# A change to a kernel

A Trainium2 kernel in raw Bass. Each change is traced through the code before it is run; then its result is given, and at the end why.

## The inputs

From the reference program:

~~~python
kernel_name = 'mk_conv_attn_hybrid_d2_conv_nhwc256_r4_418cd7'
~~~

The reference program's inputs, by name, type and shape:

~~~text
x: float32 [32, 56, 56, 64]
L0_conv_kernel: float32 [3, 3, 64, 64]
L1_attn_Wk: float32 [64, 64]
L1_attn_bk: float32 [64]
L1_attn_Wq: float32 [64, 64]
L1_attn_bq: float32 [64]
L1_attn_Wv: float32 [64, 64]
L1_attn_bv: float32 [64]
L1_attn_Wr: float32 [64, 64]
L1_attn_br: float32 [64]
L1_ffn_Wg: float32 [64, 8]
L1_ffn_bg: float32 [8]
L1_ffn_W1: float32 [8, 64, 256]
L1_ffn_b1: float32 [8, 256]
L1_ffn_W2: float32 [8, 256, 64]
L1_ffn_b2: float32 [8, 64]
~~~

## The kernel

This version passes the check below. Parts that the changes do not touch are left out, as marked.

~~~python
from contextlib import ExitStack
import concourse.bass as bass
from concourse import mybir
F32 = mybir.dt.float32
I32 = mybir.dt.int32
U32 = mybir.dt.uint32
ALU = mybir.AluOpType
ACT = mybir.ActivationFunctionType
AX = mybir.AxisListType
IMAGES, HW, C = 32, 56, 64
PAIRS = IMAGES // 2
TOKENS = HW * HW
# ... lines 13 to 15 left out
JB = J // NB
BL = JB * 64
ROWS = HW // NB
TQ, TR = 112, 28
LC = 112
# ... lines 21 to 26 left out
E, HID = 8, 256
# ... lines 28 to 31 left out
CLASSES = E * (E - 1) // 2
BLK = 512
BT = BLK // 128
RW = 132
COL_X, COL_W, COL_ID = C, 2 * C, 2 * C + 2
NOWHERE = 0xFFFFFF
OPENED = -(-2 * TOKENS // BLK)
NO_BLOCK = CLASSES + OPENED * PAIRS
FIRST_TURN = 5
PER_TURN = 12
HALF = BLK // 2
HALVES_MAX = ALL // HALF + CLASSES - 1
TURNS = PAIRS + 2
TAIL0 = PER_TURN * (TURNS - FIRST_TURN)
TAIL = -(-(HALVES_MAX - 2 * TAIL0) // 2)
# ... lines 47 to 50 left out
W2_AT = HID + 1
WW = W2_AT + 2 * (2 * C + 2)
UNIT = 128
assert SLOTS >= 2 * (TAIL0 + TAIL)
TAIL_RING, TAIL_W = 8, 6
assert PER_TURN % RING == 0
EARLY, QUEUED = 6, 2
def guaranteed(pairs):
    return -((CLASSES * (BLK - 1) - pairs * 2 * TOKENS) // BLK)
for turn_ in range(FIRST_TURN, TURNS):
    taken = PER_TURN * (turn_ - FIRST_TURN)
    assert guaranteed(turn_ - 2) >= taken + EARLY + LEAD
    assert guaranteed(turn_ - 1) >= taken + PER_TURN + LEAD
assert guaranteed(PAIRS - 1) >= TAIL0
ENDS, ENDED = PER_TURN - 2, PER_TURN - 1
GUESS = float(0x5f3759df - 0x400000 + 0x40000000)
SPAN = 160.56
BATCHES = tuple((b,) for b in range(NB))
CONV_BATCHES = tuple((b,) for b in range(CB))
GROUPS_OF_ROWS = tuple((i, k) for i in range(2) for k in range(NB))
# ... lines 71 to 220 stand in the diff
    steps = []
    for i in range(PER_TURN):
        for name, at in BLOCK_STEPS:
            if engine in at:
                steps.append((at[engine][i], len(steps), name, (i,), 0))
    for name, args, behind, at in STEPS:
        if engine in at:
            assert len(at[engine]) == len(args), name
# ... lines 229 to 233 left out
PRE_KINDS = ("tx", "gs", "cv", "yt", "k", "qv", "qb", "kt", "cx", "m", "out", "xg", "lg", "rt", "qt")
# ... lines 235 to 244 left out
assert all(max(behind for _, _, behind in PROGRAMS[e]) <= TURNS - PAIRS for e in PROGRAMS)
# ... lines 246 to 255 left out
def build_program(nc, x, conv, Wk, bk, Wq, bq, Wv, bv, Wr, br, Wg, bg, W1, b1, W2, b2, out):
    ctx = ExitStack()
    with ctx:
        def sb(name, shape, dt=F32):
            return ctx.enter_context(nc.sbuf_tensor(name, shape, dt))
        def sem(name):
            return ctx.enter_context(nc.semaphore(name))
        rows = nc.dram_tensor("rows", ((NO_BLOCK + 1) * BLK, RW), F32)
        w_of = nc.dram_tensor("w_of", (CLASSES * 128, WW), F32)
# ... lines 265 to 271 left out
        conv_y = sb("conv_y", [128, TOKENS])
# ... lines 273 to 295 left out
        queue = sb("queue", [2, SLOTS], I32)
# ... lines 297 to 302 left out
        y_sb = sb("y_sb", [128, 2, BLK])
        y_w = sb("y_w", [128, BT, 2, C])
        o_sb = sb("o_sb", [128, 2, BT, C])
        filler = sb("filler", [128, RW])
# ... lines 307 to 310 left out
        t_w1 = t_w[:, :, :, 0:W2_AT]
# ... lines 312 to 314 left out
        Wg2 = sb("Wg2", [128, 2, E])
        ident = sb("ident", [128, 128])
        before = sb("before", [128, 128])
# ... lines 318 to 324 left out
        bq_sb = sb("bq_sb", [LC, 128])
        mix_bv = sb("mix_bv", [128, 128])
        bkr = sb("bkr", [128, 3])
        bg_sb = sb("bg_sb", [128, E])
# ... lines 329 to 337 left out
        w1_raw = keys[:, 0:E * (HID + 1)].rearrange("p (e m) -> p e m", e=E)
        w2_raw = keys[:, 2056:2056 + E * (2 * C + 2)].rearrange("p (e m) -> p e m", e=E)
        w_raw = conv_y[:, 0:512].rearrange("p (w m) -> p w m", w=4)
        conv_raw = conv_y[:, 512:512 + 384].rearrange("p (w m) -> p w m", w=6)
        conv_abs = conv_y[:, 896:896 + 384].rearrange("p (w m) -> p w m", w=6)
        bv_mask = conv_y[:, 1280:1408]
        psum = ctx.enter_context(nc.psum_tensor("psum", [128, 8, 512], F32))
        HB0, PRE0, YB, TB = 0, 2, 6, 7
# ... lines 346 to 352 stand in the diff
                 "qmul_pool ctx_dve "
                 "xn_act loading gate_dve ids_pool gate_act sorting cleared first_cleared scattered0 scattered1 scattered2 scattered3 "
                 "scattered4 scattered5 scattered6 queue_end "
                 "rows_in0 rows_in1 rows_in2 rows_in3 rows_in4 rows_in5 "
# ... lines 357 to 360 left out
                 "t_w0 t_w1 t_w2 t_w3 t_w4 t_w5 t_w6 t_w7 t_x_full t_x_ready t_h_full t_h_ready t_y_half t_y_ready "
                 "t_o_full t_o_read t_o_step t_o_ready t_stored0 t_stored1")
# ... lines 363 to 418 left out
        def blocks_done(name, block, per=1, more=0):
# ... lines 420 to 450 left out
        def tail_done(name, k, per=1):
            return S[name], per * (k + 1)
        def tail_in(name, k, per):
            return S[f"{name}{k % TAIL_RING}"], per * (k // TAIL_RING + 1)
        def tail_stored(k):
            return S[f"t_stored{k % 2}"], 16 * BT * (k // 2 + 1)
        def turn_block(n):
            return (n - FIRST_TURN) * (PER_TURN // RING)
        block = ctx.enter_context(nc.Block())
        @block.sync
        def _(sp):
# ... lines 462 to 481 stand in the diff
                    load_tok(n)
                if name == "raw_free":
                    i, part = a
                    if i == 0 or not isinstance(n, int) or n + 1 < PAIRS:
# ... lines 486 to 491 stand in the diff
                else:
                    dst = rows[bass.ds(k * BLK, blocks * BLK), :]
                return dst.rearrange("(p t) w -> p t w", t=BT)
            def clear(k, cleared):
                sp.dma_start(block_rows(k, 1), block_rows(NO_BLOCK, 1)).then_inc(S[cleared], 16)
            def load_raw(n, i, part):
                src = xp[row(n), i]
                if not isinstance(n, int):
                    src = src.rearrange("o m -> (o m)")
                r = slice(16 * part, min(16 * part + 16, TR))
                body = src.rearrange("(q r c) -> q r c", q=TQ, r=TR)
                loaded = S[f"raw_loaded{i}{part}"]
                sp.dma_start(raw[0:TQ, r, 64:128], body[:, r]).then_inc(loaded, 16)
                sp.dma_start(raw[2:TQ, r, 0:64], body[0:TQ - 2, r]).then_inc(loaded, 16)
            def load_tok(n):
                src = xp[row(n)]
                if not isinstance(n, int):
                    src = src.rearrange("o i m -> (o i) m")
                src = src.rearrange("i (p j c) -> (i p) j c", p=64, c=C)
                sp.dma_start(x_tok[:, :, :], src).then_inc(S["x_loaded"], 16)
            def load_rows(k, count, tokens, w, rows_in, w_in):
                first = sp.value_load(queue[0:1, k:k + 1], min_val=0, max_val=NO_BLOCK * BLK)
                src = rows[bass.ds(first, count), :].rearrange("(p t) w -> p t w", t=count // 128)
                sp.dma_start(tokens, src).then_inc(rows_in, 16)
                of = sp.value_load(queue[1:2, k:k + 1], min_val=0, max_val=(CLASSES - 1) * UNIT)
                sp.dma_start(w, w_of[bass.ds(of, 128), :]).then_inc(w_in, 16)
            def load_block(q4, r):
                load_rows(2 * (q4 * RING + r), BLK, xb[:, r, :, :], wb[:, r, :], S[f"rows_in{r}"], S[f"w_in{r}"])
            def begin():
                sp.wait_ge(S["tables_stored"], 16 * TABLE_STORES)
# ... lines 522 to 525 left out
            def blk(name, q4, i, n, slot):
# ... lines 527 to 538 left out
                if not (isinstance(q4, int) and q4 == 0 and i < RING - LEAD):
                    sp.wait_ge(*ring_done("o_stored", block_at(q4, i + LEAD - RING), 2, 16 * BT))
# ... lines 541 to 552 left out
            def tail(k):
                if TAIL_W <= k + 4 < TAIL:
                    sp.wait_ge(*tail_done("t_y_ready", k + 4 - TAIL_W))
# ... lines 556 to 560 left out
            def end():
                sp.wait_ge(*ring_done("o_stored", LAST, 2, 16 * BT))
                sp.wait_ge(*ring_done("o_stored", block_at(LAST[0], LAST[1] - 1), 2, 16 * BT))
                sp.wait_ge(*tail_stored(TAIL - 2))
                sp.wait_ge(*tail_stored(TAIL - 1))
            turns("sp", sp, pre, blk, begin, last, tail, end)
        @block.gpsimd
        def _(pool):
            count = 0
            def const(ins):
                nonlocal count
                count += 1
                ins.then_inc(S["consts_pool"], 1)
                pool.wait_ge(S["consts_pool"], count)
# ... lines 575 to 606 left out
            def pre(n, name, *a):
                if name == "qn":
# ... lines 609 to 611 left out
                    pool.tensor_tensor(q, q, q_sum[:, b % 2, :].unsqueeze(2).to_broadcast(
                        [LC, CH * 16, GROUPS]), ALU.mult).then_inc(S["qmul_pool"], 1)
# ... lines 614 to 618 left out
                elif name == "sorted":
# ... lines 620 to 622 left out
                    pool.wait_ge(S["first_cleared"], 16 * (CLASSES + 1))
                    pool.wait_ge(*at("cleared", n, 16 * OPENED))
# ... lines 625 to 639 left out
            def tail(k):
                if k >= 3:
                    pool.wait_ge(*tail_done("t_o_ready", k - 3))
# ... lines 643 to 645 left out
            def blk(name, q4, i, n, slot):
                if name == "b_sc" and not (isinstance(q4, int) and q4 == 0 and i == 0):
                    scatter_out(*block_at(q4, i - 1))
# ... lines 649 to 693 stand in the diff
                    act.wait_ge(*at("centred_dve", n, k + 1))
                    act.wait_ge(*at("var_dve", n, k))
                    js = slice(JB * b, JB * b + JB)
                    act.activation(ln_sq[:, :, :], (xc if layer == 0 else xn2)[:, js, :], ACT.Square) \
                        .then_inc(S["ln_act"], 1)
                elif name == "norm":
                    act.wait_ge(*at("gn_dve", n, 19))
                    r = a[0]
                    for i in range(2):
                        scale, shift = gn[:, 14 + i:15 + i], gn[:, 16 + i:17 + i]
                        for h in ((slice(0, 128),) if r > 0 else (slice(64, 128), slice(0, 64))):
                            part = xpad[h, i, 14 * r + int(r == 0 and h.start == 0):14 * r + 14, 1:1 + HW]
                            ins = act.activation(part, part, ACT.Identity, bias=shift[h, :], scale=scale[h, :])
                    ins.then_inc(S["norm_act"], 1)
                elif name == "qv":
# ... lines 709 to 712 left out
                    act.copy(VT[0:LC, c0:c0 + 2, :], part[:, :, 1, :]).then_inc(S["v_act"], 1)
# ... lines 714 to 722 left out
                elif name == "tx":
                    i, grp = a
                    src = bank_of(n, name, *a)
# ... lines 726 to 728 left out
                    dst = xpad[:, i, 0:HW, 1:1 + HW].rearrange("p r (h q) -> p r h q", h=2)[:, :, :, 4 * grp:4 * grp + 4]
                    act.copy(dst, src[:, 0:448].rearrange("p (k r h) -> p r h k", k=4, h=2)) \
                        .then_inc(pre_free(n, fill), 1)
                elif name == "cv":
                    b = a[0]
                    src = bank_of(n, name, b)
# ... lines 735 to 740 left out
                elif name == "qb":
# ... lines 742 to 744 left out
                    src = bank_of(n, name, b)
                    act.copy(Q[:, b % 2, :], src[:, 0:BL]).then_inc(pre_free(n, fill), 1)
# ... lines 747 to 771 left out
            def gelu(q4, i, q):
                for e in range(2):
# ... lines 774 to 777 left out
                    act.activation(h_sb[:, e, q, :], psum[:, HB0 + e, :], ACT.Gelu,
                                   bias=w2b[:, i, e, 2 * C + q:2 * C + q + 1]).then_inc(S["h_ready"], 1)
            def evacuate(q4, i):
                act.wait_ge(*blocks_done("y_full", (q4, i), 1, 1))
                act.wait_ge(*blocks_done("yt_full", block_at(q4, i - 2), 1, 1))
                act.activation(y_sb[:, i % 2, :], psum[:, YB, :], ACT.Identity,
                               bias=w1b[:, i, HID:HID + 1]).then_inc(S["y_free"], 1)
            def turned(q4, i):
# ... lines 786 to 788 left out
                act.copy(xts[C:128, i % 2, :], psum[COL_X:COL_W, TB, :]).then_inc(S["xt_free"], 1)
# ... lines 790 to 796 left out
            def gelu_tail(k, q):
# ... lines 798 to 800 left out
                if k >= 1:
                    act.wait_ge(S["t_y_half"], 2 * (k - 1) + q + 1)
                for v in range(2):
                    t = slice(HALF * v, HALF * v + HALF)
                    for e in range(2):
                        act.activation(h_sb[:, e, q, t], psum[:, HB0 + 2 * q + e, t], ACT.Gelu,
                                       bias=t_w2[:, k % TAIL_W, v, e, 2 * C + q:2 * C + q + 1]) \
                            .then_inc(S["t_h_ready"], 1)
            def tail_x(k):
                act.wait_ge(*tail_done("t_x_full", k))
                if k >= 2:
                    act.wait_ge(S["t_h_full"], 2 * (k - 2) + 2)
                act.copy(xts[0:C, k % 2, :], psum[COL_X:COL_W, T_IN, :])
                act.copy(xts[C:128, k % 2, :], psum[COL_X:COL_W, T_IN, :]).then_inc(S["t_x_ready"], 1)
            def tail(k):
                if k == 0:
                    tail_x(0)
                    tail_x(1)
# ... lines 819 to 833 stand in the diff
        @block.tensor
        def _(pe):
            pe.wait_ge(S["consts_pool"], POOL_CONSTS)
            def prepare_weights():
                pe.wait_ge(S["weights_loaded"], 16 * WEIGHT_LOADS)
                for w in range(4):
                    ins = pe.transpose(psum[:, 0, 128 * w:128 * w + 128], w_raw[:, w, :], ident[:, :])
                ins.then_inc(S["weights_t"], 1)
                pe.wait_ge(S["consts_dve"], DVE_CONSTS - 1)
                pe.matmul(psum[:, 0, 0:128], bv_mask, WT4[:, 3, :], start=True, stop=True).then_inc(S["weights_t"], 1)
                pe.wait_ge(S["consts_dve"], DVE_CONSTS)
# ... lines 845 to 851 stand in the diff
                if name == "tx":
                    i, grp = a
                    if grp in (0, 4):
                        pe.wait_ge(*at(f"raw_loaded{i}{grp // 4}", n, 32))
                    for r in range(4):
                        ins = pe.transpose(dst[:, TQ * r:TQ * r + TQ], raw[0:TQ, 4 * grp + r, :],
                                           ident[0:TQ, 0:TQ])
                elif name == "gs":
                    pe.wait_ge(*at("gn_dve", n, 4))
                    pe.matmul(dst[:, 0:4], pair_mean[:, :], gn[:, 0:4], start=True, stop=True)
                    ins = pe.matmul(dst[:, 4:8], pair_diff[:, :], gn[:, 0:4], start=True, stop=True)
# ... lines 863 to 997 left out
            def hidden_tail(k, q):
                if q == 0:
                    pe.wait_ge(*tail_in("t_w", k, 32))
                    pe.wait_ge(*tail_done("t_x_ready", k))
# ... lines 1002 to 1010 left out
            def outputs_tail(k, q):
                pe.wait_ge(S["t_h_ready"], 8 * k + 4 * q + 4)
                if q == 0 and k >= 2:
                    pe.wait_ge(*tail_done("t_y_ready", k - 2))
# ... lines 1015 to 1020 left out
                ins.then_inc(S["t_y_half"], 1)
            def in_tail(k):
                pe.wait_ge(*tail_in("t_rows", k, 32))
                if k >= 1:
                    pe.wait_ge(*tail_done("t_x_ready", k - 1))
# ... lines 1026 to 1028 left out
            def out_tail(k):
                pe.wait_ge(*tail_done("t_y_ready", k))
                if k >= 1:
                    pe.wait_ge(*tail_done("t_o_read", k - 1))
# ... lines 1033 to 1035 left out
                ins.then_inc(S["t_o_full"], 1)
# ... lines 1037 to 1060 left out
        def _(dve):
            count = 0
            def const(ins, hold=True):
                nonlocal count
                count += 1
                ins.then_inc(S["consts_dve"], 1)
                if hold:
                    dve.wait_ge(S["consts_dve"], count)
# ... lines 1069 to 1077 left out
            dve.wait_ge(S["consts_pool"], POOL_CONSTS)
            const(dve.tensor_scalar(cls[:, 0, :], class_row[:, :], 2.0, None, ALU.mult))
            def prepare_weights():
                dve.wait_ge(S["weights_loaded"], 16 * WEIGHT_LOADS)
# ... lines 1082 to 1087 left out
                dve.wait_ge(S["weights_t"], 1)
                const(dve.tensor_scalar(bv_mask, head_mask[:, :], bkr[:, 2:3], None, ALU.mult))
                const(dve.tensor_copy(WT4[:, :, :], psum[:, 0, :].rearrange("p (w m) -> p w m", w=4)))
                dve.wait_ge(S["weights_t"], 2)
# ... lines 1092 to 1100 left out
            def ln(n, name, layer, b=0):
                k = layer * NB + b
                js = slice(JB * b, JB * b + JB)
                src = x_tok[:, js, :]
                centred = (xc if layer == 0 else xn2)[:, js, :]
                sums, var, rstd, t = (lnv[:, layer, i, :] for i in range(4))
                if name == "ln_m":
                    for free in drained(n, ("yt", b) if layer == 0 else ("out", b)):
                        dve.wait_ge(*free)
                    dve.tensor_reduce(sums[:, js], src, AX.X, ALU.add).then_inc(S["mean_dve"], 1)
# ... lines 1111 to 1130 left out
            def gate(n, name):
# ... lines 1132 to 1225 left out
                elif name in ("queue_a", "last_q"):
                    within, first, other, of = (q_m[:, k, :, :] for k in range(4))
# ... lines 1228 to 1241 left out
                elif name in ("queue_b", "last_b"):
                    fill = ("qt", "end") if last else ("qt",)
                    dve.wait_ge(*filled(n, *fill))
                    src = bank_of(n, *fill)
                    if last or isinstance(n, int) and n == PAIRS - 1:
                        dve.wait_ge(*ring_done("w_in", LAST, RING, 16))
                    elif not isinstance(n, int) or n + 2 >= FIRST_TURN:
                        dve.wait_ge(*ring_done("w_in", block_at(turn_block(n + 2), QUEUED + LEAD - 1), RING, 16))
                    ins = dve.scalar_tensor_tensor(queue[:, :], src[0:2, 0:SLOTS], float(UNIT), queue[:, :],
                                                   ALU.mult, ALU.add)
                    if last:
                        ins.then_inc(S["queue_end"], 1)
                    else:
# ... lines 1255 to 1261 stand in the diff
                    return
                if name in GATE_AT:
                    if not (name == "queue_b" and isinstance(n, int) and n == PAIRS - 1):
                        gate(n, name)
                    return
                fill = (name,) + a
                if name == "stats":
                    i, k = a
                    for free in drained(n, *(("tx", i, grp) for grp in range(NB))):
# ... lines 1271 to 1287 left out
                elif name == "gs_end":
                    dve.wait_ge(*emptied(n, "gs"))
# ... lines 1290 to 1303 left out
                elif name == "yt":
# ... lines 1305 to 1309 left out
                    src = bank_of(n, name, b)[:, 0:BL].rearrange("p (j c) -> p j c", c=C)
                    dve.tensor_tensor(t, src, t, ALU.add).then_inc(pre_free(n, fill), 1)
                elif name == "k":
                    b = a[0]
                    if b == 0 and isinstance(n, int) and n == 0:
                        dve.wait_ge(S["tables_stored"], 16 * TABLE_STORES)
# ... lines 1316 to 1319 left out
                    src = bank_of(n, name, b)
                    dve.tensor_scalar(keys[:, BL * b:BL * b + BL], src[:, 0:BL], bkr[:, 0:1], None,
                                      ALU.add, ALU.max, accum_out=kst[:, b:b + 1]).then_inc(pre_free(n, fill), 1)
                elif name == "qv":
                    b, half = a
                    dve.wait_ge(*filled(n, name, b, half))
                    src = bank_of(n, name, b, half)
# ... lines 1327 to 1358 left out
                elif name == "cx":
                    b = a[0]
                    dve.wait_ge(*filled(n, name, b))
                    src = bank_of(n, name, b)[:, 0:C]
                    if b == 0:
                        dve.tensor_copy(ctx_s[:, :], src).then_inc(pre_free(n, fill), 1)
                    else:
                        dve.wait_ge(*emptied(n, name, b - 1))
                        dve.tensor_tensor(ctx_s[:, :], src, ctx_s[:, :], ALU.add).then_inc(pre_free(n, fill), 1)
# ... lines 1368 to 1373 left out
                elif name == "m":
                    dve.wait_ge(*filled(n, name))
                    src = bank_of(n, name)
# ... lines 1377 to 1379 left out
                elif name == "out":
                    b = a[0]
                    dve.wait_ge(*filled(n, name, b))
                    src = bank_of(n, name, b)[:, 0:BL].rearrange("p (j c) -> p j c", c=C)
# ... lines 1384 to 1386 left out
                elif name == "lg":
                    b = a[0]
                    dve.wait_ge(*filled(n, name, b))
                    src = bank_of(n, name, b)[:, 0:JB * E].rearrange("p (j e) -> p j e", e=E)
                    dve.tensor_tensor(lg[:, JB * b:JB * b + JB, :], src,
                                      bg_sb[:, :].unsqueeze(1).to_broadcast([128, JB, E]), ALU.add) \
                        .then_inc(pre_free(n, fill), 1)
            def combine(q4, i):
                dve.wait_ge(*blocks_done("yt_full", (q4, i), 1, 1))
                y = psum[:, TB, :].rearrange("p (t e c) -> p t e c", t=BT, e=2)
                w = xb[:, i, :, COL_W:COL_W + 2].unsqueeze(3).to_broadcast([128, BT, 2, C])
                if not (isinstance(q4, int) and q4 == 0 and i == 0):
# ... lines 1399 to 1401 left out
                dve.tensor_tensor(y_w[:, :, 0, :], y_w[:, :, 0, :], y_w[:, :, 1, :], ALU.add).then_inc(S["o_step"], 1)
                dve.wait_ge(*blocks_done("o_step", (q4, i), 1, 1))
                if not (isinstance(q4, int) and q4 == 0 and i < 2):
                    dve.wait_ge(*ring_done("o_stored", block_at(q4, i - 2), 2, 16 * BT))
# ... lines 1406 to 1411 stand in the diff
                row = t_xb[:, k % TAIL_RING, :, :]
                y = psum[:, T_OUT, :].rearrange("p (t e c) -> p t e c", t=BT, e=2)
                w = row[:, :, COL_W:COL_W + 2].unsqueeze(3).to_broadcast([128, BT, 2, C])
                dve.wait_ge(*tail_done("t_o_full", k))
                dve.wait_ge(*(tail_done("t_o_ready", k - 1) if k >= 1 else blocks_done("o_ready", LAST, 1, 1)))
                dve.tensor_tensor(y_w[:, :, :, :], y, w, ALU.mult).then_inc(S["t_o_read"], 1)
                dve.wait_ge(*tail_done("t_o_read", k))
                dve.tensor_tensor(y_w[:, :, 0, :], y_w[:, :, 0, :], y_w[:, :, 1, :], ALU.add).then_inc(S["t_o_step"], 1)
                dve.wait_ge(*tail_done("t_o_step", k))
                dve.wait_ge(*(tail_stored(k - 2) if k >= 2 else
                              ring_done("o_stored", block_at(LAST[0], LAST[1] + k - 1), 2, 16 * BT)))
                dve.tensor_tensor(o_sb[:, k % 2, :, :], y_w[:, :, 0, :], row[:, :, 0:C], ALU.add) \
                    .then_inc(S["t_o_ready"], 1)
            def blk(name, q4, i, n, slot):
                if isinstance(n, int) and n == TURNS - 1 and slot in (ENDS, ENDED):
                    for step in ("queue_b", "last_a", "last_q") if slot == ENDS else ("last_b",):
                        gate(PAIRS - 1, step)
                if name == "b_yt" and not (isinstance(q4, int) and q4 == 0 and i == 0):
                    combine(*block_at(q4, i - 1))
            def last():
# ... lines 1432 to 1438 stand in the diff
        'L1_attn_Wr', 'L1_attn_br', 'L1_ffn_Wg', 'L1_ffn_bg', 'L1_ffn_W1', 'L1_ffn_b1', 'L1_ffn_W2', 'L1_ffn_b2']
def kernel(**inputs):
    import numpy as np
    import concourse.bacc as bacc
# ... lines 1443 to 1454 left out
~~~

## The check

Each version is built for the chip and then run in the instruction-level simulator with its race detector on. The run must end, and the outputs must be finite and agree with the reference within bounds. A version can fail by a data race, a semaphore race, a deadlock, NaN or inf, wrong values, a read of memory that it has not written, or a refusal by the build. The simulator fills memory that was never written with NaN and refuses most reads of bytes that still belong to an earlier tile. The race detector takes semaphore waits and drains, with what follows from them, as order. Queue order serves between TensorE's matmuls and transposes, except in the row-tile case below; on another engine it does not order a compute instruction's write after an earlier compute instruction's read, whatever the distance. It also counts as data races, when nothing orders them, two engines on one PSUM bank and 32-partition quadrant, reads included; two matmuls from different row tiles of one tiling mode into one bank and quadrant; and two Pool instructions in which different Q7 cores both read or both write the same 16 partitions, the cores being counted from each operand's start partition. A wait on an engine's compute instruction covers its earlier compute instructions. Most reads of SBUF or PSUM bytes last written under another tensor's name are refused, padding included.

## Change 1, to the kernel above

~~~diff
--- before.py
+++ after.py
@@ -71,150 +71,150 @@
 HALVES = tuple((b, half) for b in range(NB) for half in range(2))
 STEPS = (
     ("clear", tuple((k,) for k in range(OPENED)), 0, dict(
-        sp=(0, 16.41, 16.83, 117.24, 120.68, 121.1, 121.52, 136.69, 137.11, 137.53, 137.95, 138.37, 138.79,))),
+        sp=(0, 0, 17.24, 118.4, 121.84, 122.26, 122.68, 126.97, 127.07, 130.43, 131.23, 131.54, 131.8,))),
     ("tx", GROUPS_OF_ROWS, 0, dict(
-        pe=(1.99, 6.42, 6.86, 9.46, 10.24, 14.45, 14.89, 19.06, 23.93, 25.61, 28.13, 30.48, 32.77, 33.21,),
-        act=(5.11, 7.06, 10.66, 11.16, 12.17, 15.49, 15.99, 27.34, 30.46, 30.95, 32.05, 32.54, 34.22, 35.54,))),
+        pe=(1.99, 6.42, 9.46, 9.62, 10.24, 10.34, 14.89, 23.93, 25.28, 25.61, 28.13, 31.41, 32.09, 33.21,),
+        act=(11.16, 11.28, 11.41, 12.17, 12.42, 13.82, 15.49, 27.34, 30.95, 32.05, 32.54, 34.07, 34.22, 35.54,))),
     ("raw_free", ((0, 0), (0, 1), (1, 0), (1, 1)), 0, dict(
-        sp=(10.1, 15.54, 16.43, 25.63,))),
+        sp=(15.52, 15.8, 15.93, 46.62,))),
     ("stats", tuple((i, k) for i in range(2) for k in range(4)), 0, dict(
         dve=(17.52, 25.99, 29.83, 34.98, 38.52, 42.94, 45.01, 46.91,))),
     ("gs", ((),), 0, dict(
-        pe=(47.95,),
-        act=(7.08,),
-        dve=(49.37,))),
+        pe=(48.03,),
+        act=(3.75,),
+        dve=(49.74,))),
     ("gs_end", ((),), 0, dict(
         dve=(49.82,))),
     ("norm", tuple((r,) for r in range(4)), 0, dict(
-        act=(52.88, 61.23, 77.88, 95.47,))),
+        act=(55.26, 61.23, 78.96, 96.55,))),
     ("cv", CONV_BATCHES, 0, dict(
         pe=(57.29, 62.98, 82.72, 94.73, 103.22, 107.54, 129.95, 137.06,),
-        act=(64.53, 68.79, 87.6, 105.73, 108.1, 114.92, 139.88, 150.85,))),
+        act=(64.53, 68.79, 87.6, 105.73, 108.1, 112.45, 142.5, 150.85,))),
     ("tok", ((),), 0, dict(
-        sp=(153.5,))),
+        sp=(140.16,))),
     ("yt", BATCHES, 0, dict(
-        pe=(151.55, 155.26, 156.93, 167.76, 171.99, 173.83, 178.45,),
-        dve=(164.87, 165.43, 170.04, 173.25, 175.93, 177.55, 180.86,))),
+        pe=(151.55, 155.26, 156.93, 167.76, 171.89, 173.73, 178.35,),
+        dve=(164.35, 165.43, 168.95, 169.94, 175.83, 177.45, 180.76,))),
     ("ln_m", tuple((0, b) for b in range(NB)), 1, dict(
-        dve=(8.41, 8.94, 13.76, 14.3, 16.45, 21.91, 22.45,))),
+        dve=(8.47, 9, 13.66, 14.2, 16.35, 21.81, 22.05,))),
     ("ln_x", tuple((0, b) for b in range(NB)), 1, dict(
-        dve=(10.02, 12.15, 14.84, 19.23, 20.84, 22.99, 23.53,))),
+        dve=(9.92, 12.05, 14.74, 19.13, 20.74, 22.89, 23.43,))),
     ("ln_sq", tuple((0, b) for b in range(NB)), 1, dict(
-        act=(11.65, 14.97, 16.58, 20.43, 22.7, 24.73, 26.82,))),
+        act=(11.55, 14.87, 16.48, 20.33, 22.6, 24.63, 26.72,))),
     ("ln_v", tuple((0, b) for b in range(NB)), 1, dict(
-        dve=(13.22, 15.91, 19.76, 21.38, 24.06, 25.46, 29.29,))),
+        dve=(13.12, 15.81, 19.66, 21.28, 23.96, 25.36, 29.19,))),
     ("ln_r", ((0,),), 1, dict(
-        dve=(30.45,))),
+        dve=(30.35,))),
     ("ln_c", tuple((0, b) for b in range(NB)), 1, dict(
-        dve=(33.36, 33.9, 34.44, 35.46, 41.5, 47.39, 48.83,))),
+        dve=(33.26, 33.8, 34.34, 35.36, 41.4, 47.6, 48.64,))),
     ("k", BATCHES, 1, dict(
-        pe=(34.78, 39.14, 39.64, 43.71, 46.28, 49.23, 49.84,),
-        dve=(37.95, 40.59, 42.03, 46, 48.29, 53.12, 53.65,))),
+        pe=(34.68, 39.04, 39.54, 43.61, 46.18, 49.44, 50.94,),
+        dve=(37.85, 40.49, 41.93, 45.9, 48.5, 53.33, 54.75,))),
     ("qv", HALVES, 1, dict(
-        pe=(34, 35.39, 37.32, 40.43, 41.48, 42.93, 44.33, 45.39, 46.89, 48.46, 50.62, 53.37, 54.63, 55.52,),
-        act=(35.21, 36.88, 39.02, 41.92, 42.81, 44.33, 45.82, 46.71, 48.38, 49.66, 52.11, 56, 56.33, 56.85,),
-        dve=(35.99, 40.22, 41.13, 42.57, 44.64, 45.64, 46.54, 47.93, 49.45, 52.75, 55.56, 58.84, 60.57, 62.31,))),
+        pe=(33.9, 35.29, 37.22, 40.33, 41.38, 42.83, 44.23, 45.29, 46.79, 48.67, 50.83, 52.11, 53.2, 53.58,),
+        act=(35.11, 36.78, 37.85, 38.92, 40.53, 42.71, 44.23, 44.97, 45.72, 46.08, 46.43, 51.09, 56.21, 57.23,),
+        dve=(35.89, 40.12, 41.03, 42.47, 44.54, 45.54, 46.44, 48.14, 49.66, 52.96, 55.77, 59.05, 60.78, 62.52,))),
     ("qs", BATCHES, 1, dict(
-        dve=(54.19, 55.93, 57.47, 59.2, 60.94, 62.68, 64.18,))),
+        dve=(54.4, 56.14, 57.68, 59.41, 61.15, 62.89, 64.39,))),
     ("kmax", ((),), 1, dict(
-        dve=(57.3,))),
+        dve=(57.55,))),
     ("exp", ((0,), (1,)), 1, dict(
-        act=(57.18, 65.68,))),
+        act=(57.92, 65.89,))),
     ("kt", BATCHES, 1, dict(
-        pe=(61.62, 62.44, 66.88, 69.49, 71.27, 73.05, 73.5,),
-        act=(63.44, 63.98, 69.23, 69.81, 71.92, 75.05, 75.63,))),
+        pe=(61.83, 62.65, 67.09, 69.7, 71.48, 73.26, 73.71,),
+        act=(63.65, 64.19, 70.02, 72.13, 72.31, 75.26, 75.84,))),
     ("ksum", ((),), 1, dict(
-        dve=(67.14,))),
+        dve=(66.61,))),
     ("cx", BATCHES, 1, dict(
-        pe=(67.7, 68.59, 70.38, 71.72, 73.95, 76.01, 77.39,),
-        dve=(68.92, 70.38, 71.87, 72.25, 77.45, 77.84, 78.22,))),
+        pe=(67.91, 68.8, 70.59, 71.93, 74.16, 76.22, 77.29,),
+        dve=(69.13, 70.59, 72.08, 72.46, 77.35, 77.74, 78.12,))),
     ("qn", BATCHES, 1, dict(
-        dve=(69.12, 70.61, 74.94, 76.19, 80.03, 81.28, 85.23,),
-        pool=(71.5, 72.58, 76.3, 77.56, 83.9, 84.98, 86.59,))),
+        dve=(69.33, 70.82, 73.7, 77.61, 79.93, 81.24, 85.13,),
+        pool=(68.8, 69.44, 70.57, 71.71, 77.46, 83.8, 86.49,))),
     ("m", ((),), 1, dict(
-        pe=(79.3,),
-        dve=(79.17,))),
+        pe=(79.2,),
+        dve=(79.07,))),
     ("qb", BATCHES, 1, dict(
-        pe=(74.84, 78.29, 79.5, 79.95, 89.72, 90.89, 92.07,),
-        act=(76.2, 79.48, 81.5, 82.28, 90.32, 91.49, 94.08,))),
+        pe=(75.05, 78.19, 79.4, 81.19, 88.99, 90.79, 91.97,),
+        act=(76.41, 79.87, 82.18, 82.44, 91.39, 92.87, 93.98,))),
     ("out", BATCHES, 1, dict(
-        pe=(80.39, 80.9, 88.72, 90.4, 91.57, 92.75, 100.74,),
-        dve=(82.54, 83.08, 90.32, 91.49, 92.67, 97.49, 102.33,))),
+        pe=(80.29, 80.8, 88.62, 90.3, 91.47, 93.43, 101.42,),
+        dve=(82.44, 82.98, 91.39, 91.66, 92.57, 98.17, 103.01,))),
     ("ln_m", tuple((1, b) for b in range(NB)), 1, dict(
-        dve=(83.62, 84.15, 92.03, 93.74, 94.82, 98.56, 105.07,))),
+        dve=(83.52, 84.05, 91.93, 93.64, 94.72, 98.46, 104.97,))),
     ("ln_x", tuple((1, b) for b in range(NB)), 1, dict(
-        dve=(84.69, 86.49, 93.21, 95.36, 99.1, 100.17, 105.74,))),
+        dve=(83.87, 85.67, 93.11, 95.26, 99, 100.07, 105.64,))),
     ("ln_sq", tuple((1, b) for b in range(NB)), 1, dict(
-        act=(82.8, 93.56, 94.95, 98.69, 103.87, 105.21, 106.95,))),
+        act=(82.31, 93.46, 94.85, 98.59, 103.77, 106.85, 107.42,))),
     ("ln_v", tuple((1, b) for b in range(NB)), 1, dict(
-        dve=(90.85, 94.28, 98.02, 99.64, 104.54, 106.28, 107.62,))),
+        dve=(84.86, 94.18, 97.92, 99.54, 104.44, 106.18, 107.52,))),
     ("ln_r", ((1,),), 1, dict(
-        dve=(108.29,))),
+        dve=(109.6,))),
     ("ln_c", tuple((1, b) for b in range(NB)), 1, dict(
-        dve=(111.2, 111.73, 112.27, 115.25, 115.79, 116.81, 119.73,))),
+        dve=(111.21, 111.74, 112.28, 115.26, 115.8, 116.82, 119.74,))),
     ("xg", BATCHES, 1, dict(
-        pe=(113.37, 113.94, 114.66, 119.37, 120.01, 122.23, 126.28,),
-        act=(109.73, 115.37, 116.68, 119.79, 121, 124.44, 126.52,))),
+        pe=(113.27, 113.84, 114.56, 119.27, 119.91, 122.13, 126.18,),
+        act=(109.63, 115.27, 116.58, 119.69, 120.9, 124.34, 126.42,))),
     ("rw", BATCHES, 1, dict(
-        act=(117.38, 121.69, 131.76, 133.9, 138.87, 141.77, 149.83,))),
+        act=(117.28, 121.8, 128.4, 131.66, 138.77, 141.63, 143.56,))),
     ("lg", BATCHES, 1, dict(
-        pe=(115.52, 116.45, 117.98, 122.8, 125.38, 127.53, 128.43,),
-        dve=(116.68, 117.65, 119.6, 124.09, 127.27, 128.66, 129.63,))),
+        pe=(115.42, 116.35, 117.88, 122.7, 125.28, 127.43, 128.33,),
+        dve=(116.58, 117.55, 120.29, 120.84, 127.86, 129.53, 129.59,))),
     ("gate_a", ((),), 1, dict(
-        dve=(129.76,))),
+        dve=(129.66,))),
     ("gate_e", ((),), 1, dict(
-        act=(140.33,))),
+        act=(143.38,))),
     ("route_a", ((),), 1, dict(
-        dve=(136.42,))),
+        dve=(139.32,))),
     ("rt", ((),), 1, dict(
-        pe=(144.6,))),
+        pe=(144.5,))),
     ("gate_b", ((),), 1, dict(
-        dve=(144.07,))),
+        dve=(143.97,))),
     ("route_b", ((),), 1, dict(
-        dve=(146.27,))),
+        dve=(147,))),
     ("route_c", ((),), 1, dict(
-        dve=(150.1,))),
+        dve=(150.68,))),
     ("route_d", ((),), 2, dict(
-        dve=(0,))),
+        dve=(0.41,))),
     ("queue_a", ((),), 2, dict(
-        dve=(5.41,))),
+        dve=(7.17,))),
     ("qt", ((),), 2, dict(
-        pe=(19.6,))),
+        pe=(20.06,))),
     ("queue_b", ((),), 2, dict(
-        dve=(24.6,))),
+        dve=(25.01,))),
     ("ids", ((),), 1, dict(
-        pool=(109.13,))),
+        pool=(109.03,))),
     ("sorted", ((),), 2, dict(
-        pool=(1.89,))),
+        pool=(2.8,))),
     ("sc", tuple((j,) for j in range(J)), 2, dict(
-        pool=(2.91, 3.95, 9.22, 10.26, 11.3, 12.34, 13.38, 14.42, 19.69, 20.73, 21.77, 22.81, 33.65, 42.31, 43.35,
-             44.39, 45.43, 46.47, 47.51, 48.55, 49.59, 50.63, 51.67, 52.71, 53.75, 54.79, 55.83, 56.87, 57.91,
-             58.95, 59.99, 61.03, 62.07, 63.11, 73.65, 78.63, 87.67, 88.71, 89.75, 90.79, 91.83, 92.87, 101.85,
-             102.89, 103.93, 104.97, 106.01, 107.05, 108.09,))),
+        pool=(3.32, 4.36, 9.63, 10.67, 11.71, 12.75, 13.79, 14.83, 20.1, 21.14, 22.18, 23.22, 34.06, 42.72,
+            43.76, 44.8, 45.84, 46.88, 47.92, 48.96, 50, 51.04, 52.08, 53.12, 54.16, 55.2, 56.24, 57.28, 58.32,
+            59.36, 60.42, 61.46, 62.5, 63.54, 73.57, 78.55, 87.62, 88.66, 89.7, 90.74, 91.78, 92.82, 101.8,
+            102.82, 103.83, 104.87, 105.91, 106.95, 107.99,))),
 )
 BLOCK_STEPS = (
     ("b_h0", dict(
-        pe=(0.02, 8.15, 15.23, 24.26, 31.42, 56.41, 81.68, 102.45, 123.86, 135.96, 146.13, 153.22),
-        act=(1.42, 9.28, 18.54, 25.26, 33.03, 72.58, 92.38, 108.54, 127.91, 137.19, 147.37, 154.46))),
+        pe=(0.02, 6.81, 16.49, 25.9, 32.31, 56.41, 81.68, 102.45, 123.86, 135.96, 146.13, 153.22,),
+        act=(1.42, 9.28, 19.8, 26.9, 33.92, 72.58, 92.38, 108.54, 124.08, 137.19, 149.38, 154.46,))),
     ("b_ev", dict(
-        act=(0, 8.68, 19.73, 23.23, 31.44, 62.83, 88.04, 106.18, 123.83, 134.92, 145.91, 153.6))),
+        act=(0, 8.68, 20.99, 24.87, 32.33, 62.83, 88.04, 106.18, 123.83, 134.92, 145.91, 153.6,))),
     ("b_h1", dict(
-        pe=(2.86, 10.99, 20.45, 27.08, 36.88, 75.57, 94.29, 117.53, 129.51, 142.53, 150.09, 156.48),
-        act=(2.6, 12.67, 20.96, 27.84, 43.14, 76.7, 97.08, 118.4, 129.09, 142.79, 151.29, 156.13))),
+        pe=(2.86, 10.99, 21.71, 28.72, 37.77, 75.57, 94.29, 117.53, 129.51, 142.53, 150.09, 156.48,),
+        act=(2.6, 12.67, 22.22, 29.48, 44.03, 76.7, 93.82, 118.4, 129.09, 144.22, 151.29, 156.13,))),
     ("b_xt", dict(
-        pe=(0, 3.5, 12.73, 28.46, 38.59, 69.93, 78.73, 101.73, 121.29, 126.92, 143.27, 149.29),
-        act=(0.3, 7.55, 13.85, 29.33, 39.35, 70.8, 79.98, 99.21, 122.71, 132.78, 144.79, 152.48))),
+        pe=(0, 3.5, 13.99, 30.1, 39.48, 69.93, 78.73, 101.73, 121.29, 126.92, 143.27, 149.29,),
+        act=(0.3, 7.55, 15.11, 30.97, 40.24, 70.8, 79.98, 99.21, 122.71, 132.78, 144.79, 152.48,))),
     ("b_y0", dict(
-        pe=(4.24, 15.98, 20.9, 28.91, 51.68, 87.04, 99.06, 111.64, 134.28, 143.92, 150.53, 158.22))),
+        pe=(4.24, 15.98, 22.16, 30.55, 52.57, 87.04, 99.06, 111.64, 134.28, 143.92, 150.53, 158.22,))),
     ("b_yt", dict(
-        pe=(1.56, 9.79, 25.95, 33.55, 42.38, 72.61, 93.24, 112.43, 124.45, 141.38, 147.23, 154.32),
-        dve=(2.71, 10.56, 27.7, 36.36, 65.55, 73.13, 95.89, 112.81, 124.22, 142.48, 148.51, 156.49))),
+        pe=(1.56, 9.79, 26.93, 32.77, 43.27, 72.61, 93.24, 112.43, 124.45, 141.38, 147.23, 154.32,),
+        dve=(2.71, 12.95, 28.96, 38, 66.44, 73.13, 95.89, 112.81, 124.22, 142.48, 148.51, 156.49,))),
     ("b_ld", dict(
-        sp=(0.02, 10.97, 25.61, 28.66, 35.7, 44.36, 47.38, 114.22, 117.66, 121.94, 133.67, 150.48))),
+        sp=(0.02, 5.06, 16.07, 18.26, 26.5, 45.55, 48.57, 114.22, 117.66, 121.94, 133.67, 156.57,))),
     ("b_y1", dict(
-        pe=(5.37, 17.44, 22.88, 30.03, 52.92, 88.28, 100.29, 120.85, 135.51, 145.69, 152.78, 159.18))),
+        pe=(5.37, 17.44, 24.14, 31.67, 53.81, 88.28, 100.29, 120.85, 135.51, 145.69, 152.78, 159.18,))),
     ("b_sc", dict(
-        pool=(4.99, 15.46, 29.42, 38.08, 67.27, 79.67, 97.62, 115.38, 127.4, 144.2, 150.23, 158.22))),
+        pool=(4.99, 15.46, 30.68, 44.83, 68.16, 79.67, 97.51, 115.38, 122.58, 129.79, 154.86, 159.11,))),
 )
 BLOCK_KINDS = tuple(name for name, _ in BLOCK_STEPS)
 def program(engine):
@@ -346,7 +346,7 @@
         T_Y, T_OUT, T_IN = (4, 6), 5, 7
         def sems(names):
             return {name: sem(name) for name in names.split()}
-        S = sems("weights_loaded consts_pool consts_dve weights_t tables_stored "
+        S = sems("weights_loaded experts_loaded consts_pool consts_dve weights_t tables_stored "
                  "x_loaded raw_loaded00 raw_loaded01 raw_loaded10 raw_loaded11 "
                  "pre_full0 pre_full1 pre_full2 pre_full3 pre_free0 pre_free1 pre_free2 pre_free3 "
                  "gn_dve norm_act mean_dve centred_dve var_dve rsqrt_dve normed_dve ln_act v_act qs_dve kmax_dve exp_act "
@@ -462,20 +462,17 @@
             def row(n):
                 return n if isinstance(n, int) else bass.ds(n, 1)
             def pre(n, name, *a):
-                if name == "clear":
-                    if isinstance(n, int) and n == 0 and a[0] == 0:
-                        sp.wait_ge(S["consts_dve"], 1)
-                        load_raw(0, 0, 0)
-                        load_raw(0, 0, 1)
-                        sp.wait_ge(S["consts_pool"], POOL_CONSTS)
-                        load_tok(0)
-                        sp.dma_start(block_rows(NO_BLOCK, 1), filler[:, :].unsqueeze(1).to_broadcast([128, BT, RW])) \
-                            .then_inc(S["first_cleared"], 16)
-                        sp.wait_ge(S["first_cleared"], 16)
-                    if isinstance(n, int) and n == 0:
+                if name == "clear" and n > 0:
+                    if n == 1:
                         for c in range(a[0], CLASSES, OPENED):
                             clear(c, "first_cleared")
                     clear(n * OPENED + CLASSES + a[0], "cleared")
+                elif name == "clear" and a[0] == 0:
+                    sp.wait_ge(S["consts_dve"], 1)
+                    load_raw(0, 0, 0)
+                    load_raw(0, 0, 1)
+                    sp.wait_ge(S["consts_dve"], 3)
+                    load_weights(0)
                 if name == "tok" and not (isinstance(n, int) and n == 0):
                     sp.wait_ge(*at("xn_act", n, 0))
                     sp.sem_inc(S["loading"], 1)
@@ -486,6 +483,58 @@
                         sp.wait_ge(*filled(n, "tx", i, 3 if part == 0 else 6))
                         sp.sem_inc(S["loading"], 1)
                         load_raw(n + i, 1 - i, part)
+                    if n == 0 and a == (0, 1):
+                        load_weights(1)
+                        load_tok(0)
+                        load_experts()
+                    if n == 0 and a == (1, 1):
+                        fill_first()
+                        store_tables()
+                        clear_first()
+            def weight(dst, src):
+                sp.dma_start(dst, src, allow_slow_non_contiguous=True).then_inc(S["weights_loaded"], 16)
+            def expert(dst, src):
+                sp.dma_start(dst, src, allow_slow_non_contiguous=True).then_inc(S["experts_loaded"], 16)
+            def load_weights(i):
+                h = slice(64 * i, 64 * i + 64)
+                for w, mat in enumerate((Wq, Wv, Wk, Wr)):
+                    weight(w_raw[h, w, h], mat)
+                weight(conv_raw[h, 0:3, :], conv[i].rearrange("x ci co -> ci x co"))
+                weight(Wg2[h, i, :], Wg)
+                weight(bkr[h, 0:1], bk.rearrange("(c o) -> c o", o=1))
+                weight(bkr[h, 1:2], br.rearrange("(c o) -> c o", o=1))
+                weight(bq_sb[:, h], bq.unsqueeze(0).to_broadcast([LC, 64]))
+                weight(bkr[h, 2:3], bv.rearrange("(c o) -> c o", o=1))
+                weight(conv_raw[64:128, 3:6, :], conv[2].rearrange("x ci co -> ci x co"))
+                if i == 1:
+                    weight(bg_sb[:, :], bg.unsqueeze(0).to_broadcast([128, E]))
+            def load_experts():
+                expert(w1_raw[0:C, :, 0:HID], W1.rearrange("e d h -> d e h"))
+                expert(w1_raw[0:C, :, HID:HID + 1], b2.rearrange("e (c o) -> c e o", o=1))
+                for q in range(2):
+                    expert(w2_raw[:, :, C * q:C * q + C], W2[:, 128 * q:128 * q + 128, :].rearrange("e p c -> p e c"))
+                    expert(w2_raw[:, :, 2 * C + q:2 * C + q + 1],
+                         b1[:, 128 * q:128 * q + 128].rearrange("e (p o) -> p e o", o=1))
+            def store_tables():
+                sp.wait_ge(S["experts_loaded"], 16 * EXPERT_LOADS)
+                for k in range(1, E):
+                    first = k * (k - 1) // 2
+                    w1_of = w_of[:, 0:W2_AT].rearrange("(c h d) m -> h d c m", c=CLASSES, h=2)[:, :, first:first + k, :]
+                    w2_of = w_of[:, W2_AT:WW].rearrange("(c p) (h m) -> h p c m", c=CLASSES, h=2)[:, :, first:first + k, :]
+                    sp.dma_start(w1_of[0], w1_raw[0:C, 0:k, :]).then_inc(S["tables_stored"], 16)
+                    sp.dma_start(w1_of[1], w1_raw[0:C, k:k + 1, :].to_broadcast([C, k, HID + 1])) \
+                        .then_inc(S["tables_stored"], 16)
+                    sp.dma_start(w2_of[0], w2_raw[:, 0:k, :]).then_inc(S["tables_stored"], 16)
+                    sp.dma_start(w2_of[1], w2_raw[:, k:k + 1, :].to_broadcast([128, k, 2 * C + 2])) \
+                        .then_inc(S["tables_stored"], 16)
+            def fill_first():
+                sp.wait_ge(S["consts_pool"], POOL_CONSTS)
+                sp.dma_start(block_rows(NO_BLOCK, 1), filler[:, :].unsqueeze(1).to_broadcast([128, BT, RW])) \
+                    .then_inc(S["first_cleared"], 16)
+            def clear_first():
+                sp.wait_ge(S["first_cleared"], 16)
+                for c in range(OPENED):
+                    clear(CLASSES + c, "cleared")
             def block_rows(k, blocks):
                 if isinstance(k, int):
                     dst = rows[k * BLK:(k + blocks) * BLK, :]
@@ -649,45 +698,8 @@
             turns("pool", pool, pre, blk, None, lambda: scatter_out(*LAST), tail, lambda: None)
         @block.scalar
         def _(act):
-            loads = 0
-            def load(dst, src):
-                nonlocal loads
-                act.dma_start(dst, src, allow_slow_non_contiguous=True).then_inc(S["weights_loaded"], 16)
-                loads += 1
-            act.wait_ge(S["consts_dve"], 3)
-            for i in range(2):
-                h = slice(64 * i, 64 * i + 64)
-                for w, mat in enumerate((Wq, Wv, Wk, Wr)):
-                    load(w_raw[h, w, h], mat)
-                load(conv_raw[h, 0:3, :], conv[i].rearrange("x ci co -> ci x co"))
-                load(Wg2[h, i, :], Wg)
-                load(bkr[h, 0:1], bk.rearrange("(c o) -> c o", o=1))
-                load(bkr[h, 1:2], br.rearrange("(c o) -> c o", o=1))
-                load(bq_sb[:, h], bq.unsqueeze(0).to_broadcast([LC, 64]))
-                load(bkr[h, 2:3], bv.rearrange("(c o) -> c o", o=1))
-            load(conv_raw[64:128, 3:6, :], conv[2].rearrange("x ci co -> ci x co"))
-            load(bg_sb[:, :], bg.unsqueeze(0).to_broadcast([128, E]))
-            load(w1_raw[0:C, :, 0:HID], W1.rearrange("e d h -> d e h"))
-            load(w1_raw[0:C, :, HID:HID + 1], b2.rearrange("e (c o) -> c e o", o=1))
-            for q in range(2):
-                load(w2_raw[:, :, C * q:C * q + C], W2[:, 128 * q:128 * q + 128, :].rearrange("e p c -> p e c"))
-                load(w2_raw[:, :, 2 * C + q:2 * C + q + 1],
-                     b1[:, 128 * q:128 * q + 128].rearrange("e (p o) -> p e o", o=1))
-            assert loads == WEIGHT_LOADS
             def pre(n, name, *a):
                 fill = (name,) + a
-                if name == "gs" and isinstance(n, int) and n == 0:
-                    act.wait_ge(S["weights_loaded"], 16 * WEIGHT_LOADS)
-                    for k in range(1, E):
-                        first = k * (k - 1) // 2
-                        w1_of = w_of[:, 0:W2_AT].rearrange("(c h d) m -> h d c m", c=CLASSES, h=2)[:, :, first:first + k, :]
-                        w2_of = w_of[:, W2_AT:WW].rearrange("(c p) (h m) -> h p c m", c=CLASSES, h=2)[:, :, first:first + k, :]
-                        act.dma_start(w1_of[0], w1_raw[0:C, 0:k, :]).then_inc(S["tables_stored"], 16)
-                        act.dma_start(w1_of[1], w1_raw[0:C, k:k + 1, :].to_broadcast([C, k, HID + 1])) \
-                            .then_inc(S["tables_stored"], 16)
-                        act.dma_start(w2_of[0], w2_raw[:, 0:k, :]).then_inc(S["tables_stored"], 16)
-                        act.dma_start(w2_of[1], w2_raw[:, k:k + 1, :].to_broadcast([128, k, 2 * C + 2])) \
-                            .then_inc(S["tables_stored"], 16)
                 if name == "ln_sq":
                     layer, b = a
                     k = NB * layer + b
@@ -819,15 +831,6 @@
                 if k < TAIL:
                     gelu_tail(k, 0)
                     gelu_tail(k, 1)
-                if 1 <= k <= TAIL:
-                    act.wait_ge(S["t_y_half"], 2 * k)
-                    if k >= 3:
-                        act.wait_ge(*tail_done("t_o_full", k - 3))
-                    for v in range(2):
-                        t = slice(HALF * v, HALF * v + HALF)
-                        ins = act.activation(y_sb[:, (k - 1) % 2, t], psum[:, T_Y[(k - 1) % 2], t], ACT.Identity,
-                                             bias=t_w1[:, (k - 1) % TAIL_W, v, HID:HID + 1])
-                    ins.then_inc(S["t_y_ready"], 1)
                 if k + 2 < TAIL:
                     tail_x(k + 2)
             turns("act", act, pre, blk, lambda: turned(0, 0), lambda: evacuate(*LAST), tail, lambda: None)
@@ -845,7 +848,7 @@
             def pre(n, name, *a):
                 if name not in PRE_KINDS:
                     return
-                if name == "gs" and isinstance(n, int) and n == 0:
+                if name == "tx" and a == (1, 0) and n == 0:
                     prepare_weights()
                 dst, full = bank_of(n, name, *a), S[f"pre_full{place(n, (name,) + a)[0]}"]
                 pe.wait_ge(*empty(n, name, *a))
@@ -1255,7 +1258,7 @@
                         ins.then_inc(pre_free(n, fill), 1)
                 assert steps - GATE_AT[name] == GATE_LEN[name], name
             def pre(n, name, *a):
-                if name == "gs" and isinstance(n, int) and n == 0:
+                if name == "stats" and a == (1, 0) and n == 0:
                     prepare_weights()
                 if name in ("ln_m", "ln_x", "ln_v", "ln_r", "ln_c"):
                     ln(n, name, *a)
@@ -1406,6 +1409,15 @@
                 dve.tensor_tensor(o_sb[:, i % 2, :, :], y_w[:, :, 0, :], xb[:, i, :, 0:C], ALU.add) \
                     .then_inc(S["o_ready"], 1)
             def tail(k):
+                if 1 <= k <= TAIL:
+                    dve.wait_ge(S["t_y_half"], 2 * k)
+                    if k >= 3:
+                        dve.wait_ge(*tail_done("t_o_full", k - 3))
+                    for v in range(2):
+                        t = slice(HALF * v, HALF * v + HALF)
+                        ins = dve.tensor_scalar(y_sb[:, (k - 1) % 2, t], psum[:, T_Y[(k - 1) % 2], t],
+                                                t_w1[:, (k - 1) % TAIL_W, v, HID:HID + 1], None, ALU.add)
+                    ins.then_inc(S["t_y_ready"], 1)
                 k -= 2
                 if not 0 <= k < TAIL:
                     return
@@ -1432,7 +1444,7 @@
                 combine(*LAST)
             turns("dve", dve, pre, blk, None, last, tail, lambda: None)
 TABLE_STORES = 4 * (E - 1)
-WEIGHT_LOADS = 2 * 10 + 2 + 2 + 4
+WEIGHT_LOADS, EXPERT_LOADS = 2 * 10 + 2, 2 + 4
 POOL_CONSTS = 2 + 3 + 10 + 2 + 4 + 2 + 2
 DVE_CONSTS = 3 + E + 2 + 2 + 1 + 6 + 3
 _INS = ['x', 'L0_conv_kernel', 'L1_attn_Wk', 'L1_attn_bk', 'L1_attn_Wq', 'L1_attn_bq', 'L1_attn_Wv', 'L1_attn_bv',
~~~

### Trace

1. The diff, hunk by hunk.
 - STEPS and BLOCK_STEPS: new issue times. `clear` on sp is now 0, 0, 17.24, ...; `raw_free` is 15.52, 15.8, 15.93, 46.62.
 - Semaphores: adds `experts_loaded`.
 - sp `pre`: turn 0 `clear` now starts raw and `load_weights(0)`. `raw_free` (0,1) adds `load_weights(1)`, `load_tok(0)`, `load_experts()`; (1,1) adds `fill_first`, `store_tables`, `clear_first`.
 - sp helpers: `weight`, `expert` and the loaders write w_raw, conv_raw, Wg2, bkr, bq_sb, bg_sb, w1_raw, w2_raw, and w_of in DRAM.
 - act: loses its loads, `assert loads == WEIGHT_LOADS`, the wait on `weights_loaded`, the table stores, and the y_sb evacuation in `tail`.
 - pe: `prepare_weights` moves from `gs` to `tx` (1,0).
 - dve: `prepare_weights` moves to `stats` (1,0); `tail` gains the y_sb evacuation from banks 4 and 6.
 - Constants: `WEIGHT_LOADS, EXPERT_LOADS = 2 * 10 + 2, 2 + 4`.

2. sp clears. OPENED = ceil(6272/512) = 13 and CLASSES = 28. For turn 0, `clear_first` issues 13 clears of blocks 28 to 40, as `clear(n * OPENED + CLASSES + a[0], "cleared")` did. The 28 class clears go out at n = 1, over a[0] = 0..12 with stride 13. With the filler store, `first_cleared` reaches 16 * 29, which is what `16 * (CLASSES + 1)` on Pool needs. `clear_first` waits for `first_cleared` 16 before copying from NO_BLOCK, and at that moment the filler store is the only possible incrementer. The counts agree.

3. Is `n > 0` safe where n is not an int? Other lines use `isinstance(n, int)`, so they allow for n being a register value. The `turns` driver is left out, and how such a value compares is not printed. No verdict rests on it.

4. `load_tok(0)` loses its own `consts_pool` wait. It now follows the `raw_free` (0,1) wait `filled(n, "tx", i, ... 6)`, and PE begins with `pe.wait_ge(S["consts_pool"], POOL_CONSTS)`. The order follows through PE, so this closes.

5. Experts: `expert` runs 2 + 2*2 = 6 times, and `store_tables` waits for 16 * EXPERT_LOADS = 96. The first later writer of `keys` is DVE `k`, which waits `tables_stored` 16 * TABLE_STORES; 7 * 4 = 28 stores. This agrees.

6. Weights: count the increments of `weights_loaded`. In `load_weights(i)`: four from `for w, mat in enumerate((Wq, Wv, Wk, Wr))`, then conv[i], Wg2, bk, br, bq, bv, which makes 10. The next line is `weight(conv_raw[64:128, 3:6, :], conv[2]...)`. It stands at the indentation of the function body, before `if i == 1:`, so it runs for i = 0 too. Call 0 issues 11 DMAs. Call 1 issues 11 plus bg_sb, which is 12. The total is 23, that is 368, while WEIGHT_LOADS = 22 and the waits are at 352. In the old code that conv[2] load stood after the loop and ran once, giving 20 + 2. The removed assert would have caught the difference.

7. What does the extra load touch? DMA number 11 (call 0) and DMA number 22 (call 1) both write conv_raw[64:128, 3:6, :], in conv_y columns 512 + 3*64 to 512 + 6*64. Does anything order them? Between them sp waits `consts_dve`-free `filled` values: tx groups 3 and 6 of image half 0. PE reaches those through `raw_loaded00`, `raw_loaded01` and `consts_pool`; none waits on `weights_loaded` before `tx` (1,0). ACT no longer waits on `weights_loaded` at all. So no wait covers DMA 11 when DMA 22 is issued. Both are issued by sp, but the Trainium skill's page "DMA: Bandwidth & Descriptors" states that two DMAs on one queue are not ordered in their writes, and that only the completion semaphore gives an order. This is an unordered write after write on SBUF.

8. Consequence at the waits. `pe.wait_ge(S["weights_loaded"], 16 * WEIGHT_LOADS)` at 352 can be met with any 352 of the 368 posted. The same page warns that DMAs sharing one semaphore can fill each other's count before one has landed. bg_sb, or the second conv[2], can still be in flight when DVE's `prepare_weights` goes on. That is a semaphore race too. The reads of conv_raw by DVE stand in left-out lines, so the write pair in step 7 is the printed fault. Both writes carry the same values, so a finite wrong result is not the likely form.

9. Moved `prepare_weights`. PE reaches `tx` (1,0) after tx (0,6), and sp issues `load_weights(1)` after that fill. DVE reaches `stats` (1,0) after the four `stats` of half 0, which need only the tx (0, *) drains by ACT. DVE runs its part before its own tx (1, *) waits. PE uses bank 0, which no PRE bank (2 to 5) shares. There is no cycle.

10. `tail` on DVE, TAIL trips. k = 1: waits `t_y_half` 2, reads bank T_Y[0] = 4, writes y_sb slot 0. k = 2: waits 4, bank 6, slot 1. k = 3: waits 6 and t_o_full of 0, so PE has finished reading slot 0. Then the combine for k-2 waits t_o_full(k-2), whose y was evacuated one trip earlier, so there is no cycle. PE refills a T_Y bank only after `t_y_ready` k-2. At k = TAIL the last y goes out, and trips TAIL and TAIL+1 combine the rest.

11. Operand legality there: fp32 tensor from PSUM, [128, 1] pointer from SBUF t_w1, output in SBUF. One tensor input from PSUM is allowed for VectorE. For the reuse of t_w, sp waits `t_y_ready` k-2. DVE now raises it after `t_y_half`, and PE raised that after `t_h_ready` 8k+8, so the t_w2 reads by ACT are covered as well.

12. Weighing. The doubled conv[2] load is certain on every schedule. DMA 22 writes before its own increment can bring the count to 352, so the unordered pair of writes is met before the ambiguous wait. The data race is forecast first, with the semaphore race on `weights_loaded` as the nearest alternative. The tail move and the moved preparation look sound.

Verdict before the run: it fails with a data race (chance of passing: 5 in 100).

### Result

The version failed with a data race.

~~~text
RaceCondition: Single-core race (core 0)
WRITE(conv_y) without proper synchronization with prior op WRITE(conv_y) that updates weights_loaded to 176, but this WRITE only waited on weights_loaded >= 0. Both are SDMA packets (numbered per (queue, engine) ring, over the whole run, in the order their producers registered them): prior is packets on HWDGE queue of SP (qSPDynamicHW) engines 0,1,2,3,4,5,6,7,8,9,10,11,12,13,14,15 (#14 on engine 0); current is packets on HWDGE queue of SP (qSPDynamicHW) engines 0,1,2,3,4,5,6,7,8,9,10,11,12,13,14,15 (#29 on engine 0): same ring (engine 0), but no packet from #14 up to (not including) #29 carrie [cut]
Prior Instruction I-68 :  SP DMACopy out=[dt.float32@conv_y_set+201408:[[3136, 64], [64, 3], [1, 64]]] in=[dt.float32@in_L0_conv_kernel_set+24576:[[64, 64], [4096, 3], [1, 64]]] queue=qSPDynamicHW mode=Copy oob_is_err=True cce_op=AluOpType.bypass single_packet=False ant_dge_precooked=False  update:S[weights_loaded]+=16
Current Instruction I-87 :  SP DMACopy out=[dt.float32@conv_y_set+201408:[[3136, 64], [64, 3], [1, 64]]] in=[dt.float32@in_L0_conv_kernel_set+24576:[[64, 64], [4096, 3], [1, 64]]] queue=qSPDynamicHW mode=Copy oob_is_err=True cce_op=AluOpType.bypass single_packet=False ant_dge_precooked=False  update:S[weights_loaded]+=16
~~~

## Trying a fix

Step 7 found this. The message's 176 is the prior I-68's value on `weights_loaded`, 11 DMAs of 16: `load_weights(0)` stores `conv[2]` too early. I-87 is its repeat in `load_weights(1)`, having waited for 0. Step 6's count stands: 23 loads against `WEIGHT_LOADS` of 22. The ring sentence is cut.

~~~diff
--- before.py
+++ after.py
@@ -506,6 +506,6 @@
                 weight(bq_sb[:, h], bq.unsqueeze(0).to_broadcast([LC, 64]))
                 weight(bkr[h, 2:3], bv.rearrange("(c o) -> c o", o=1))
-                weight(conv_raw[64:128, 3:6, :], conv[2].rearrange("x ci co -> ci x co"))
                 if i == 1:
+                    weight(conv_raw[64:128, 3:6, :], conv[2].rearrange("x ci co -> ci x co"))
                     weight(bg_sb[:, :], bg.unsqueeze(0).to_broadcast([128, E]))
             def load_experts():
~~~

The two calls now issue 10 and 12 loads, 22 in all, so `weights_loaded` ends at 352, exactly what PE and DVE wait for, and no two loads write the same bytes. The patch adds no wait and so no cycle. The risk is a second fault hidden until now, in the moved clears, the earlier `prepare_weights`, the new issue times or the tail evacuation on DVE. The printed waits of these close, which weighs toward a pass. Chance of passing: 84 in 100.

The patched version passed the check.

The run confirms that one `conv[2]` load and a total of 22 pass; the patched version was not run on a chip. It cures the fault, because one of the two writes is gone, and adds no wait and gives up nothing. The cause's "stores `conv[2]` too early" is wrong: the line loads it, and the fault is the repeat. A single load under `if i == 0:` would also do. No run tested the other hunks alone.

## Why change 1 failed

The deciding rule is in the Trainium skill's page "DMA: Bandwidth & Descriptors": one queue does not order two DMAs' writes; a completion semaphore does. Before the change the `conv[2]` load stood after the loop and ran once, and `assert loads == WEIGHT_LOADS` guarded the count.

On a chip the reported pair alone is benign, because both copies carry the same bytes. The same line also raises the total to 23 × 16 = 368 against a wait of 352. By the DMA page's warning about DMAs sharing a semaphore, `prepare_weights` could then read a weight that has not landed. That harm is possible, not run.

The trace in hindsight. Steps 6 and 7 decided it, and they hold.

Step 8's second fault, the wait that can be met before every weight has landed, was not reported. The patched version lacks it, since its loads add up to exactly the awaited count.

Step 3 left `n > 0` open because `turns` is not printed. The patched version keeps that line and passes, so it is settled for the build and simulator. Step 8 also noted that the reads of `conv_raw` lie in left-out lines. The pass also supports steps 9 to 11 on the moved preparation and the DVE tail in simulation.

To carry over. When unrolled loads become a helper called once per half, check each formerly single load for its guard, and recount the increments against the awaited constant, especially if the assert on that count was removed.
